# A change to a kernel

A Trainium2 kernel in raw Bass. Each change is traced through the code before it is run; then its result is given, and at the end why.

## The inputs

From the reference program:

~~~python
kernel_name = 'mk_conv_preact_d4_conv_nchw16_e4bbe3'
~~~

The reference program's inputs, by name, type and shape:

~~~text
x: float32 [16, 16, 256, 256]
L0_conv_weight: float32 [16, 16, 3, 3]
L1_conv_W1: float32 [4, 1, 3, 3]
L1_conv_b1: float32 [4]
L1_conv_Wred: float32 [1, 4, 1, 1]
L1_conv_bred: float32 [1]
L1_conv_Wspan: float32 [9, 1, 1, 1]
L1_conv_bspan: float32 [9]
L1_conv_W2: float32 [16, 64, 3, 3]
L1_conv_b2: float32 [16]
L1_conv_Weca: float32 [3]
L2_conv_w: float32 [16]
L2_conv_b: float32 [1]
~~~

## The kernel

This version passes the check below. Parts that the changes do not touch are left out, as marked.

~~~python
from contextlib import ExitStack
import concourse.bass as bass
from concourse import mybir
IMAGES, CHANNELS, SIDE = 16, 16, 256
FEATURES = 4
BLOCK = 8
BLOCKS = SIDE // BLOCK
HALF = BLOCKS // 2
GROUP = 8
PAD = SIDE + 2
PIXELS = SIDE * SIDE
PAIRS = BLOCKS // 2
P = 128
GROUPS = 4
ROW_N = CHANNELS * PAD
EULER = 2.718281828459045
XSLOTS = 2
WINDOW = 6
WINDOWS = 21
STEPS = (WINDOWS + 1) // 2
# ... lines 21 to 29 stand in the diff
             (7, 0): range(24, 26), (7, 1): range(26, 29), (7, 2): range(29, 32)}
X_STEPS = {8: range(0, 8), 9: range(8, 16)}
ADD_STEPS = {0: range(0, 3), 1: range(3, 8), 2: range(8, 13), 3: range(13, 16)}
Y_STEPS = {0: (0, 0, 2, 4), 1: (4, 6, 8, 10), 2: (10, 12, 14, 16)}
RING_T, RING_B = 16, 18
# ... lines 35 to 44 left out
def pass_table():
    upto = {(2, 2): 3, (3, 0): 5, (3, 1): 7, (3, 2): 9, (STEPS, 0): 76, (STEPS, 1): 80}
    for d in range(4, STEPS):
        for part in range(PARTS):
            upto[d, part] = 9 * (d - 3) + 3 * (part + 1)
    table, done = {}, 0
    for d in range(STEPS + 1):
        for part in range(PARTS):
# ... lines 53 to 55 left out
            done = end
# ... lines 57 to 63 left out
def build(nc, x, consts, n_scr, out):
# ... lines 65 to 69 left out
    with ctx:
        def sb(name, shape):
            return ctx.enter_context(nc.sbuf_tensor(name, shape, f32))
        def sem(name):
            return ctx.enter_context(nc.semaphore(name))
        xt = sb("xt", [P, XSLOTS * BLOCKS, PAD])
        rt = sb("rt", [P, 4, 2, GROUPS * PAD])
        near_t = sb("near_t", [P, RING_T, PAD])
        near_b = sb("near_b", [P, RING_B + 2, PAD])
        ft = [sb(f"ft{k}", [P, GROUPS, 2, PAD]) for k in range(2)]
# ... lines 80 to 86 stand in the diff
        w0s = sb("w0s", [P, 6, 32])
        same = sb("same", [P, 6, 32])
        first = sb("first", [32, PAD])
        w1 = sb("w1", [P, 3, 32])
        wq = sb("wq", [P, 32])
        wab = sb("wab", [P, 2, 2, 3, 32])
# ... lines 93 to 101 stand in the diff
        ysum, ysq = sb("ysum", [P, PAIRS]), sb("ysq", [P, PAIRS])
        mvh, gsh, tvh = sb("mvh", [P, 2]), sb("gsh", [P, 4]), sb("tvh", [P, 4])
        mvt, gst, tvt = sb("mvt", [P, 2]), sb("gst", [P, 4]), sb("tvt", [P, 4])
        rs = [sb(f"rs{k}", [P, 2]) for k in range(4)]
        nb0 = sb("nb0", [P, 1])
        sv_new, sv = sb("sv_new", [P, 4]), sb("sv", [P, 4])
# ... lines 108 to 124 left out
        vs = sb("vs", [P, SIDE])
# ... lines 126 to 128 left out
        obi = sb("obi", [P, BLOCKS])
        gm3 = sb("gm3", [P, 4])
        psum = ctx.enter_context(nc.psum_tensor("psum", [P, 8, 512], f32))
        small_h, small_t, small_l, small_y = psum[:, 1, :], psum[:, 0, :], psum[:, 5, :], psum[:, 3, 256:]
        consts_in, borders_in, const_made = sem("consts_in"), sem("borders_in"), sem("const_made")
        x_loaded = [sem(f"x_{k}_loaded") for k in range(X_SEMS)]
        x_wrapped = sem("x_wrapped")
        first_kept = sem("first_kept")
        chain = [sem("chain_head"), sem("chain_tail")]
        x_stats, x1_stats, y_squared = sem("x_stats"), sem("x1_stats"), sem("y_squared")
        stat_ready, group_ready, var_ready, rstd_ready = (
# ... lines 140 to 147 stand in the diff
        ab_summed, ab_mult, ti_made = sem("ab_summed"), sem("ab_mult"), sem("ti_made")
        nt_loaded = [sem("near_t_even_loaded"), sem("near_t_odd_loaded")]
        nb_loaded = [sem("near_b_even_loaded"), sem("near_b_odd_loaded")]
        c_summed, c_used = sem("c_summed"), sem("c_used")
        pool_ready, logit_ready, glog_ready, gexp_ready = sem("pool_ready"), sem("logit_ready"), sem("glog_ready"), sem("gexp_ready")
        wl_ready, bias2_ready = sem("wl_ready"), sem("bias2_ready")
        z_summed, z_used = sem("z_summed"), sem("z_used")
        ext_ready, ext_turned, ext_wide, lim_ready = sem("ext_ready"), sem("ext_turned"), sem("ext_wide"), sem("lim_ready")
        coef2_ready, y_summed, y_used, y_added = sem("coef2_ready"), sem("y_summed"), sem("y_used"), sem("y_added")
        gate_ready, x2_made, leaky_made = sem("gate_ready"), sem("x2_made"), sem("leaky_made")
        acc_added, means_read, vs_made = sem("acc_added"), sem("means_read"), sem("vs_made")
# ... lines 159 to 165 stand in the diff
                eng.wait_ge(on, value)
        def windows(d):
            return range(2 * d, min(2 * d + 2, WINDOWS))
        def landed(bottom, t):
            dmas = 0
            for v in range(t % 2, t + 1, 2):
                for s in windows(v % STEPS):
                    dmas += len(window_pairs(s)) + (bottom and s == 0)
            return 16 * dmas
# ... lines 175 to 189 stand in the diff
                for p in range(4):
                    for r in range(2):
                        at, row = 32 * p + 16 * r, 64 * g + 16 * p + r + 1
                        if (g, p, r) == (3, 3, 1):
                            parts += [(at, 8 * g, 7, row), (at, 8 * g + 7, 1, 0)]
                        else:
                            parts += [(at, 8 * g, 8, row)]
            return parts
        OUT_PARTS = out_parts()
        def blocks(img, b, n):
            at = (img % XSLOTS) * BLOCKS + b
            return xt[:, at:at + n, 1:SIDE + 1]
# ... lines 202 to 215 left out
        def _(sp):
# ... lines 217 to 220 left out
            for dst, src in loads:
                sp.dma_start(dst, src).then_inc(consts_in, 16)
            def load_x(n, k):
                need(sp, x_loaded[k % X_SEMS], (n * (PAIRS // X_SEMS) + k // X_SEMS) * 32)
                for b in (2 * k, 2 * k + 1):
                    src = x[n:n + 1, :, b * BLOCK:(b + 1) * BLOCK, :]
# ... lines 227 to 229 left out
            def near_top(i, d):
                t = i * STEPS + d
                sp.wait_ge(ti_made, t + 1)
                for s in windows(d):
                    for slot, pair in window_pairs(s):
                        need(sp, c_summed, i * UNITS + ((pair - RING_T) // 4 + 1 if pair >= RING_T else 0))
                        sp.dma_start(near_t[:, pair % RING_T, 1:SIDE + 1], ti[slot::4, :, s % 2, :]).then_inc(nt_loaded[t % 2], 16)
            def store_out(t, half):
                sp.wait_ge(out_made[half], (t + 1) * HALF)
                for lane, b, n, row in OUT_PARTS[half * OUT_PARTS_OF[0]:][:OUT_PARTS_OF[half]]:
                    at = (t % XSLOTS) * BLOCKS + b
                    dst = out[t:t + 1, :, row:, :]
                    sp.dma_start(bass.AP(dst.tensor, dst.offset, [[PIXELS, CHANNELS], [2 * SIDE, n], [1, SIDE]]),
                                 xt[lane:lane + CHANNELS, at:at + n, 1:SIDE + 1]).then_inc(out_stored[half], 16)
            def features(t, i, n):
                for d in range(STEPS + 1):
                    if d > 0:
                        near_top(i, d - 1)
                    if t is not None and d in OUT_STEPS:
                        store_out(t, OUT_STEPS[d])
                    if n is not None and d in X_STEPS:
                        half = int(d == max(X_STEPS))
                        need(sp, out_stored[half], i * OUT_PARTS_OF[half] * 16)
                        for k in X_STEPS[d]:
# ... lines 254 to 282 stand in the diff
            pool.wait_ge(borders_in, 32)
            def rstd(img, k, src):
                pool.wait_ge(var_ready[k], img + 1)
                nc.gpsimd.tensor_tensor(rs[k][:, :], src[:, 2:4], expo[:, :], ALU.pow).then_inc(rstd_ready[k], 1)
            def load_r(i, d):
# ... lines 288 to 296 stand in the diff
                            pool.dma_start(rt[32 * g:32 * g + 30, 2 * (t % 2) + s % 2, half, 0:GROUPS * PAD - 2],
                                           bass.AP(src.tensor, src.offset, [[ROW_N, 10], [1, 3], [1, GROUPS * PAD - 2]])
                                           ).then_inc(r_loaded[half][g // 2][t % 2], 16)
            def near_bottom(i, d):
                t = i * STEPS + d
                pool.wait_ge(fb_made, 2 * t + 2)
                for s in windows(d):
                    for slot, pair in window_pairs(s):
                        need(pool, c_summed, i * UNITS + ((pair - RING_B) // 4 + 1 if pair >= RING_B else 0))
                        kept = {0: [RING_B], 1: [1, RING_B + 1]}.get(pair, [pair % RING_B])
                        for at in kept:
                            pool.dma_start(near_b[:, at, 1:SIDE + 1], fb[t % 2][slot::4, :, s % 2, :]).then_inc(nb_loaded[t % 2], 16)
            def add_up(t, k):
                if k == 0:
                    nc.gpsimd.memset(acc[:, :], 0.0).then_inc(acc_added, 1)
                pool.wait_ge(acc_added, t * (PAIRS + 1) + k + 1)
                pool.wait_ge(y_added, t * PAIRS + k + 1)
                nc.gpsimd.tensor_tensor(acc[:, :].rearrange("p (b w) -> p b w", w=SIDE), acc[:, :].rearrange("p (b w) -> p b w", w=SIDE),
                                        blocks(t, 2 * k, 2), ALU.add).then_inc(acc_added, 1)
# ... lines 316 to 343 left out
        def _(pe):
            pe.wait_ge(consts_in, 160)
            pe.wait_ge(const_made, MADE)
            def group_stats(img, k, small, mv, mats):
                pe.wait_ge(stat_ready[k], img + 1)
                for m, mat in enumerate(mats):
                    last = nc.tensor.matmul(small[:, 2 * m:2 * m + 2], avg[:, mat, :], mv[:, :], start=True, stop=True)
# ... lines 351 to 356 stand in the diff
            def conv1(i, d, half, turn, a, g):
                t = i * STEPS + d
# ... lines 359 to 366 stand in the diff
                t = i * STEPS + d
                pe.wait_ge(fb_made, 2 * t + 2)
                need(pe, ti_made, t)
                n = len(windows(d))
                for c in range(GROUPS):
                    for g in range(GROUPS):
                        last = nc.tensor.matmul(psum[32 * c:32 * c + 32, 4 + g, 0:SIDE * n], wq[32 * g:32 * g + 32, :],
                                                fb[t % 2][32 * g:32 * g + 32, c, 0:n, :], start=True, stop=True)
                last.then_inc(q_summed, 1)
            def spans_ready(i, d, part):
                t = i * STEPS + d
                if part == 0:
                    pe.wait_ge(ft_made, 2 * t + 2)
# ... lines 380 to 382 left out
            def span(i, d, part, dx, g, c):
                t = i * STEPS + d
                n = len(windows(d))
                done = nc.tensor.matmul(psum[32 * c:32 * c + 32, 4 + g, 0:SIDE * n], wab[32 * g:32 * g + 32, int(n == 1), part, dx, :],
                                        ft[t % 2][32 * g:32 * g + 32, c, 0:n, dx:dx + SIDE], start=(dx == 0), stop=(dx == 2))
                if (dx, g, c) == (2, 1, GROUPS - 1):
                    done.then_inc(ab_summed, 1)
            def spans_conv1(i, d, part):
                half = 1 - part
# ... lines 392 to 409 left out
            def conv2(i, u, k):
# ... lines 411 to 418 left out
                for s in range(4):
                    ring, slots, kind, v = ((near_t, RING_T, 0, 2 * u + s) if s < 2 else (near_b, RING_B, 1, 2 * u + s - 2))
                    tap = (k + 3 * kind) % TAPS
                    e, dx = tap // 3, tap % 3
                    rows = 32 * s
                    at = (2 * v + e + kind) % slots
                    if kind == 1 and v == 31:
                        step = RING_B + e - at
                        last = nc.tensor.matmul(bank[rows:rows + 32, :], w2[:, kind, tap, :], ring[:, at:at + step + 1:step, dx:dx + SIDE],
                                                start=(k == 0), stop=(k == TAPS - 1))
                    elif at + 1 < slots:
                        last = nc.tensor.matmul(bank[rows:rows + 32, :], w2[:, kind, tap, :], ring[:, at:at + 2, dx:dx + SIDE],
                                                start=(k == 0), stop=(k == TAPS - 1))
                    else:
                        for j, slot in enumerate((at, 0)):
                            last = nc.tensor.matmul(bank[rows:rows + 32, SIDE * j:SIDE * (j + 1)], w2[:, kind, tap, :],
                                                    ring[:, slot, dx:dx + SIDE], start=False, stop=(k == TAPS - 1 and j == 1))
                if u == UNITS - 1 and k == TAPS - 2:
                    for d in range(3):
                        nc.tensor.matmul(bank[32:64, SIDE:2 * SIDE], w2[:, 1, 3 + d, :], near_b[:, RING_B, d:d + SIDE], start=False, stop=False)
                        nc.tensor.matmul(bank[96:128, SIDE:2 * SIDE], w2[:, 0, d, :], near_t[:, 0, d:d + SIDE], start=False, stop=False)
                if k == TAPS - 1:
                    last.then_inc(c_summed, 1)
            def head_groups(n):
                group_stats(n, 0, small_h, mvh, (0,))
            def head_bias(n):
                pe.wait_ge(w0_ready, n + 1)
                for c in range(4):
# ... lines 447 to 452 stand in the diff
                nc.tensor.matmul(small_t[:, 0:1], avg[:, 3, :], pooled[:, 0:1], start=True, stop=True).then_inc(logit_ready, 1)
            def tail_bias(t):
                pe.wait_ge(wl_ready, (t + 1) * 2)
                nc.tensor.matmul(small_l[:, 4:5], wl[:, :], ab[:, 1:2], start=True, stop=True).then_inc(bias2_ready, 1)
            def second(t, i, d, part):
                if t is not None:
                    for k in y_pairs(d, part):
                        layer2(t, k, 1)
# ... lines 461 to 464 left out
                if t is not None:
                    if (d, part) == (3, 0):
                        pe.wait_ge(y_used, (t + 1) * PAIRS)
# ... lines 468 to 472 left out
            def swap(t):
                pe.wait_ge(means_read, t + 1)
                pe.wait_ge(acc_added, (t + 1) * (PAIRS + 1))
                nc.tensor.matmul(psum[:, 3, 0:SIDE], avg[:, 2, :], acc[:, 0:SIDE], start=True, stop=False)
                nc.tensor.matmul(psum[:, 3, 0:SIDE], avg[:, 2, :], acc[:, SIDE:2 * SIDE], start=False, stop=True).then_inc(swap_summed, 1)
# ... lines 478 to 511 left out
            def layer0(n, g, part):
# ... lines 513 to 522 left out
                for dx in range(3):
                    for p in range(4):
                        for c in range(4):
                            at = (n % XSLOTS) * BLOCKS + GROUP * g + 2 * p + (part and c == 3)
                            row = 32 * ((c + part) % 4)
                            weight = w0s[row:row + 32, 3 * part + dx, :]
                            dst = psum[32 * p:32 * p + 32, 4 + c, :]
                            begin, end = part == 0 and dx == 0, part == 1 and dx == 2
                            if part and (g, p, c) == (3, 3, 3):
                                nc.tensor.matmul(dst[:, 0:SIDE], weight, xt[row:row + 32, at, dx:dx + SIDE], start=begin, stop=False)
                                last = nc.tensor.matmul(dst[:, SIDE:2 * SIDE], weight, first[:, dx:dx + SIDE], start=begin, stop=end)
                            else:
                                last = nc.tensor.matmul(dst, weight, xt[row:row + 32, at:at + 2, dx:dx + SIDE], start=begin, stop=end)
                last.then_inc((l0_begun, l0_summed)[part], 1)
            def layer2(t, k, again):
                if not again:
                    if k == 0:
                        pe.wait_ge(wl_ready, (t + 1) * 2)
                    pe.wait_ge(x2_made, t * PAIRS + k + 1)
                    need(pe, z_used, (t * PAIRS + k - 1) * 2)
                else:
                    need(pe, y_used, t * PAIRS + (k - 1 if k < 10 else k))
                nc.tensor.matmul(psum[:, y_bank(k) if again else 2 + k % 2, :], wls[:, :], blocks(t, 2 * k, 2),
                                 start=True, stop=True).then_inc((z_summed, y_summed)[again], 1)
            def middle(t, n):
                for g in range(4):
                    for part in range(2):
                        if n is not None:
                            layer0(n, g, part)
                        if t is not None:
                            if (g, part) == (0, 1):
                                for u, k in REST:
                                    conv2(t, u, k)
                            if (g, part) == (1, 0):
                                tail_logit(t)
                            if (g, part) == (2, 0):
                                group_stats(t, 2, small_t, mvt, (0,))
# ... lines 560 to 572 stand in the diff
                limits(t)
                for k in range(PAIRS):
                    layer2(t, k, 1)
                pe.wait_ge(y_used, (t + 1) * PAIRS)
                groups_y(t)
                swap(t)
            head_groups(0)
            head_bias(0)
            phases(features, middle, late)
        @block.scalar
        def _(act):
            act.wait_ge(consts_in, 160)
            act.wait_ge(const_made, MADE)
            nc.scalar.preload_act_table_set("mish")
            def top(i, d, turn):
                t = i * STEPS + d
                n = len(windows(d))
# ... lines 590 to 598 stand in the diff
                act.wait_ge(f_summed, 4 * t + turn + 1)
# ... lines 600 to 607 stand in the diff
                act.wait_ge(q_summed, t + 1)
                need(act, ti_made, t)
                nc.scalar.activation(qt[:, :, 0:n, :], psum[:, 4:8, 0:SIDE * n].rearrange("p g (s w) -> p g s w", w=SIDE),
                                     ACT.Relu, bias=bcol[:, 0:1]).then_inc(q_made, 1)
            def output(i, u):
                act.wait_ge(c_summed, i * UNITS + u + 1)
                nc.scalar.activation(psum[:, unit_bank(u), :], psum[:, unit_bank(u), :], ACT.Mish, bias=bcol[:, 2:3],
# ... lines 615 to 619 left out
            def l0_evicted(n, g):
# ... lines 621 to 624 left out
                at = (n % XSLOTS) * BLOCKS + GROUP * g
                for c in (0, 2):
                    dst = xt[:, at:at + GROUP, 1:SIDE + 1].rearrange("p (j c) w -> p c j w", c=4)
                    nc.scalar.activation(dst[:, c:c + 2, :, :], psum[:, 4 + c:6 + c, :].rearrange("p c (j w) -> p c j w", w=SIDE),
                                         ACT.Identity, bias=nb0[:, :]).then_inc(l0_used, 1)
            def wrap(n):
                for u in range(X_SEMS):
                    act.wait_ge(x_loaded[u], (n + 1) * (PAIRS // X_SEMS) * 32)
                at = (n % XSLOTS) * BLOCKS
                b = slice(at, at + BLOCKS)
                nc.scalar.activation(xt[:, b, 0:1], xt[:, b, SIDE:SIDE + 1], ACT.Copy).then_inc(x_wrapped, 1)
                nc.scalar.activation(xt[:, b, SIDE + 1:SIDE + 2], xt[:, b, 1:2], ACT.Copy).then_inc(x_wrapped, 1)
                act.wait_ge(x_wrapped, (n + 1) * 2)
                need(act, l0_summed, n * 4)
                nc.scalar.activation(first[:, :], xt[0:32, at, :], ACT.Copy).then_inc(first_kept, 1)
            def y_evicted(t, k):
                if k == 0:
                    act.wait_ge(coef2_ready, t + 1)
                act.wait_ge(y_summed, t * PAIRS + k + 1)
                need(act, y_added, t * PAIRS + k + 1 - Y_SLOTS)
                need(act, y_squared, t * PAIRS + k + 1 - Y_SLOTS)
                nc.scalar.activation(yt[:, k % Y_SLOTS, :], psum[:, y_bank(k), :],
                                     ACT.Identity, scale=inv[:, :], bias=binv[:, :]).then_inc(y_used, 1)
            def y_square(t, k):
                act.wait_ge(y_added, t * PAIRS + k + 1)
                nc.scalar.activation(yt[:, k % Y_SLOTS, :].rearrange("p (b w) -> p b w", w=SIDE), blocks(t, 2 * k, 2), ACT.Square,
                                     accum_out=ysq[:, k:k + 1]).then_inc(y_squared, 1)
            def out_blocks(t, turn):
                if turn.start == HALF:
                    act.wait_ge(coef3_ready, t + 1)
                for b in turn:
                    nc.scalar.activation(blocks(t, b, 1), blocks(t, b, 1), ACT.Identity,
                                         scale=osc[:, b:b + 1], bias=obi[:, b:b + 1]).then_inc(out_made[1], 1)
# ... lines 658 to 666 left out
            def features(t, i, n):
                for d in range(STEPS + 1):
# ... lines 669 to 679 left out
                    if n is not None and d == STEPS - 1:
                        wrap(n)
            def middle(t, n):
                for g in range(4):
                    if n is not None:
                        l0_evicted(n, g)
                    if t is not None:
                        if g == 0:
                            outputs(t, REST)
                        if g == 1:
                            act.wait_ge(gate_ready, t + 1)
# ... lines 691 to 703 stand in the diff
                    if k >= 2:
                        y_square(t, k - 2)
                y_square(t, PAIRS - 2)
                y_square(t, PAIRS - 1)
                out_blocks(t, range(HALF, BLOCKS))
# ... lines 709 to 711 left out
        def _(dve):
# ... lines 713 to 716 left out
            dve.wait_ge(const_made, MADE)
            linked = [0, 0]
            HEAD, TAIL = 0, 1
            def link(side, ins):
                linked[side] += 1
                ins.then_inc(chain[side], 1)
                dve.wait_ge(chain[side], linked[side])
            def second_moment(k, src, dst):
                V.tensor_copy(dst[:, 0:1], src[:, 0:1])
                V.scalar_tensor_tensor(out=dst[:, 1:2], in0=src[:, 0:1], scalar=src[:, 0:1], in1=src[:, 1:2],
                                       op0=ALU.mult, op1=ALU.add).then_inc(stat_ready[k], 1)
            def aggregate(side, img, done, bn, dst):
                dve.wait_ge(done, (img + 1) * PAIRS)
                link(side, V.bn_aggr(dst, bn[:, :, :].rearrange("p a b -> p (a b)")))
            def group_rstd(side, img, k, sets):
                small, gs, tv = ((small_h, gsh, tvh), (small_t, gst, tvt))[side]
                dve.wait_ge(group_ready[k], img + 1)
                link(side, V.tensor_copy(gs[:, 0:2 * sets], small[:, 0:2 * sets]))
                for s in range(sets):
                    last = V.scalar_tensor_tensor(out=tv[:, s:s + 1], in0=gs[:, 2 * s:2 * s + 1], scalar=gs[:, 2 * s:2 * s + 1],
                                                  in1=gs[:, 2 * s + 1:2 * s + 2], op0=ALU.mult, op1=ALU.subtract)
                link(side, last)
                V.tensor_scalar(tv[:, 2:2 + sets], tv[:, 0:sets], -1.0, 1e-5, ALU.mult, ALU.add).then_inc(var_ready[k], 1)
                dve.wait_ge(rstd_ready[k], img + 1)
            def inverted(i, d, part):
                t = i * STEPS + d
                n = len(windows(d))
                src = psum[:, 4:8, 0:SIDE * n].rearrange("p g (s w) -> p g s w", w=SIDE)
                product = qt[:, :, 0:n, :]
                dve.wait_ge(ab_summed, 2 * t + part + 1)
                if part == 0:
                    dve.wait_ge(q_made, t + 1)
                    V.tensor_tensor(product, src, product, ALU.mult).then_inc(ab_mult, 1)
                else:
# ... lines 751 to 753 left out
                    V.tensor_tensor(ti[:, :, 0:n, :], src, product, ALU.add).then_inc(ti_made, 1)
            def x_moments(n, k):
                dve.wait_ge(x_loaded[k % X_SEMS], (n * (PAIRS // X_SEMS) + k // X_SEMS + 1) * 32)
                V.bn_stats(bnx[:, k, :], blocks(n, 2 * k, 2)).then_inc(x_stats, 1)
            def head_moments(n):
                aggregate(HEAD, n, x_stats, bnx, mvh[:, :])
                V.scalar_tensor_tensor(out=mvh[:, 1:2], in0=mvh[:, 0:1], scalar=mvh[:, 0:1], in1=mvh[:, 1:2],
                                       op0=ALU.mult, op1=ALU.add).then_inc(stat_ready[0], 1)
            def head_weights(n):
                group_rstd(HEAD, n, 0, 1)
                V.scalar_tensor_tensor(out=w0s[:, :, :], in0=w0[:, :, :], scalar=rs[0][:, 0:1], in1=same[:, :, :],
                                       op0=ALU.mult, op1=ALU.add).then_inc(w0_ready, 1)
# ... lines 766 to 793 left out
            def z_extremes(t, k):
                dve.wait_ge(z_summed, t * PAIRS + k + 1)
                V.tensor_reduce(mnmx[:, 0, k:k + 1], psum[:, 2 + k % 2, :], AX.X, ALU.max).then_inc(z_used, 1)
                V.tensor_reduce(mnmx[:, 1, k:k + 1], psum[:, 2 + k % 2, :], AX.X, ALU.min).then_inc(z_used, 1)
            def limits(t):
# ... lines 799 to 805 left out
                for r in range(BLOCK):
                    last = V.tensor_copy(ext_r[:, CHANNELS * r:CHANNELS * (r + 1)], ext_c[:, :])
# ... lines 808 to 841 left out
            def y_sums(t):
# ... lines 843 to 845 left out
                V.tensor_scalar(vs[:, :], psum[:, 3, 0:SIDE], gm3[:, 1:2], None, ALU.add).then_inc(vs_made, 1)
                dve.wait_ge(vs_made, t + 1)
            def y_dots(t, begin, end):
                for at in range(begin, end):
                    last = V.scalar_tensor_tensor(out=junk[at % 8].rearrange("p (b w) -> p b w", b=1), in0=blocks(t, at, 1), scalar=gm3[:, 0:1],
# ... lines 851 to 854 left out
            def y_gates(t):
                link(TAIL, V.tensor_scalar(dots[:, :], dots[:, :], 0.0, None, ALU.is_gt))
                V.tensor_scalar(osc[:, :], dots[:, :], rs[3][:, 0:1], 1.0, ALU.mult, ALU.add)
                V.tensor_scalar(obi[:, :], dots[:, :], gm3[:, 2:3], None, ALU.mult).then_inc(coef3_ready, 1)
                dve.wait_ge(coef3_ready, t + 1)
            def out_blocks(t, begin, end):
                for b in range(begin, end):
                    V.tensor_scalar(blocks(t, b, 1), blocks(t, b, 1), osc[:, b:b + 1], obi[:, b:b + 1],
                                    ALU.mult, ALU.add).then_inc(out_made[0], 1)
            def features(t, i, n):
                for d in range(STEPS + 1):
# ... lines 866 to 895 left out
                    if n is not None:
                        for k in X_STEPS.get(d - 1, ()):
                            x_moments(n, k)
                        if d == STEPS - 1:
                            head_moments(n)
                if n is not None:
                    head_bias(n)
            def l0_moments(n, g):
# ... lines 904 to 909 stand in the diff
                        for k in range(4):
                            z_extremes(t, k)
                    if n is not None:
                        l0_moments(n, g)
                    if t is not None:
                        if g == 0:
                            tail_pool(t)
                            tail_gate(t)
                        if g == 1:
                            tail_weights(t)
# ... lines 920 to 932 stand in the diff
                for k in range(PAIRS):
                    y_added_up(t, k)
                y_moments(t)
                y_groups(t)
                y_sums(t)
                y_dots(t, 0, BLOCKS)
                y_gates(t)
                out_blocks(t, 0, HALF)
            for k in range(PAIRS):
                x_moments(0, k)
            head_moments(0)
            head_weights(0)
            head_bias(0)
            phases(features, middle, late)
def _weights(L0, W1, b1, Wred, bred, Wspan, bspan, W2, b2, Weca, w, b):
    import numpy as np
    c = {}
    w0 = np.zeros((P, 6, 32), np.float32)
    same = np.zeros((P, 6, 32), np.float32)
    w1 = np.zeros((P, 3, 32), np.float32)
# ... lines 953 to 959 stand in the diff
        bcol[16 * r:16 * r + 16, 2] = b2
    for row in range(0, P, 32):
        for part in range(2):
            for r_in in range(2):
                for r_out in range(2):
# ... lines 965 to 967 left out
                    for dx in range(3):
                        at, to = row + 16 * r_in, 16 * r_out
                        w0[at:at + 16, 3 * part + dx, to:to + 16] = L0[:, :, 2 - dy, 2 - dx].T
                        if dy == 1 and dx == 1:
                            same[at:at + 16, 3 * part + dx, to:to + 16] = np.eye(CHANNELS)
    def paired(f, l, last):
        slot, par = divmod(l - 1 if last else l + 1, 2)
        return 8 * f + 4 * par + slot
    for g in range(GROUPS):
# ... lines 977 to 983 stand in the diff
                for last in range(2):
# ... lines 985 to 991 stand in the diff
                            if 0 <= l + dy - 1 < BLOCK:
                                wab[at + 4 * (l + dy - 1) + f, last, 0, dx, m] = Wspan[3 * dy + dx, 0, 0, 0]
                                wab[at + 4 * (l + dy - 1) + f, last, 1, dx, m] = bspan[3 * dy + dx]
            for rest in range(8):
                for f2 in range(FEATURES):
                    wq[at + 8 * f + rest, 8 * f2 + rest] = Wred[0, f, 0, 0]
    for e in range(2):
        for par in range(2):
            for r in range(2):
                dy = 2 * e + par - r
                if 0 <= dy < 3:
                    for a in range(4):
                        for g in range(4):
                            for f in range(FEATURES):
                                k = ((a * 4 + f) * 2 + par) * 4 + g
                                for dx in range(3):
                                    top = 4 * a + g
# ... lines 1009 to 1015 stand in the diff
            for r2 in range(BLOCK):
                for c2 in range(CHANNELS):
                    k, m = 16 * r + ch, 16 * r2 + c2
                    if ch // 2 == c2 // 2:
                        avg[k, 0, m] = 1 / 16
                    if ch // 2 == ((c2 + 8) % 16) // 2:
                        avg[k, 1, m] = 1 / 16
                    if ch == (c2 + 8) % 16:
                        avg[k, 2, m] = 1.0
                    if abs(ch - c2) <= 1:
# ... lines 1026 to 1030 left out
def kernel(x, L0_conv_weight, L1_conv_W1, L1_conv_b1, L1_conv_Wred, L1_conv_bred, L1_conv_Wspan, L1_conv_bspan,
# ... lines 1032 to 1045 left out
    n_scr = nc.dram_tensor("normalised", [SIDE + 2, ROW_N], f32, kind="Internal").ap()
# ... lines 1047 to 1050 left out
~~~

## The check

Each version is built for the chip and then run in the instruction-level simulator with its race detector on. The run must end, and the outputs must be finite and agree with the reference within bounds. A version can fail by a data race, a semaphore race, a deadlock, NaN or inf, wrong values, a read of memory that it has not written, or a refusal by the build. The simulator fills memory that was never written with NaN and refuses most reads of bytes that still belong to an earlier tile.

## Change 1, to the kernel above

~~~diff
--- before.py
+++ after.py
@@ -21,9 +21,7 @@
 PARTS = 3
 Y_SLOTS = 4
 X_SEMS = 8
-N_SLOTS = 4
-N_PARTS = 8
-N_ORDER = (3, 4, 5, 7, 0, 1, 2, 6)
+X1_DMAS = (4, 4, 4, 6)
 OUT_STEPS = {6: 0, 7: 1}
 OUT_PARTS_OF = (16, 17)
 OUT_TURNS = {(6, 0): range(16, 18), (6, 1): range(18, 21), (6, 2): range(21, 24),
@@ -80,7 +78,6 @@
         fb = [sb(f"fb{k}", [P, GROUPS, 2, SIDE]) for k in range(2)]
         ti = sb("ti", [P, GROUPS, 2, SIDE])
         qt = sb("qt", [P, GROUPS, 2, SIDE])
-        n_stage = near_t[:, :, :].rearrange("p (a b) w -> p a b w", a=N_SLOTS)
         yt = sb("yt", [P, Y_SLOTS, 512])
         junk = [yt[:, k // 2, SIDE * (k % 2):SIDE * (k % 2 + 1)] for k in range(2 * Y_SLOTS)]
         w0 = sb("w0", [P, 6, 32])
@@ -93,9 +90,11 @@
         w2 = sb("w2", [P, 2, TAPS, 32])
         wl = sb("wl", [P, P])
         wls = sb("wls", [P, P])
-        avg = sb("avg", [P, 4, P])
+        avg = sb("avg", [P, 5, P])
         ident = sb("ident", [P, P])
-        bcol = sb("bcol", [P, 6])
+        bcol = sb("bcol", [P, 13])
+        mix = sb("mix", [P, 8])
+        scale1, bias1 = sb("scale1", [P, GROUPS]), sb("bias1", [P, 3, GROUPS])
         zero = sb("zero", [P, 129])
         expo = sb("expo", [P, 2])
         bnx, bn1 = (sb(n, [P, PAIRS, 6]) for n in ("bnx", "bn1"))
@@ -140,8 +139,9 @@
             [sem(f"{n}_{k}") for k in range(4)] for n in ("stat_ready", "group_ready", "var_ready", "rstd_ready"))
         w0_ready, bias0_ready, nb0_ready = sem("w0_ready"), sem("bias0_ready"), sem("nb0_ready")
         l0_begun, l0_summed, l0_used = sem("l0_begun"), sem("l0_summed"), sem("l0_used")
-        n_coef, n_made = sem("n_coef"), sem("n_made")
-        n_stored = [sem(f"n_{k}_stored") for k in range(N_SLOTS)]
+        mix_ready, mix_spread, coef1_ready = sem("mix_ready"), sem("mix_spread"), sem("coef1_ready")
+        x1_stored = [sem(f"x1_{g}_stored") for g in range(4)]
+        mean_made, mean_stored, mean_in = sem("mean_made"), sem("mean_stored"), sem("mean_in")
         r_loaded = [[[sem(f"r_{h}_{turn}_{k}_loaded") for k in range(2)] for turn in range(2)] for h in ("top", "bottom")]
         f_summed, ft_made, fb_made = sem("f_summed"), sem("ft_made"), sem("fb_made")
         q_summed, q_made = sem("q_summed"), sem("q_made")
@@ -159,7 +159,7 @@
         swap_summed, coef3_ready = sem("swap_summed"), sem("coef3_ready")
         out_made = [sem("out_top_made"), sem("out_bottom_made")]
         out_stored = [sem("out_top_stored"), sem("out_bottom_stored")]
-        MADE = 7
+        MADE = 8
         R_DMAS = 2
         def need(eng, on, value):
             if value > 0:
@@ -175,15 +175,11 @@
         LANDED = [[landed(bottom, t) for t in range(IMAGES * STEPS)] for bottom in (False, True)]
         def loaded(t):
             return 16 * R_DMAS * sum(len(windows(v % STEPS)) for v in range(t % 2, t + 1, 2))
-        def landed_n(img, j):
-            dmas = [sum(len(n_parts(k, p)) for p in range(4)) for k in N_ORDER]
-            place = range(j % N_SLOTS, N_PARTS, N_SLOTS)
-            return 16 * (img * sum(dmas[m] for m in place) + sum(dmas[m] for m in place if m <= j))
-        def n_parts(k, p):
-            row = 64 * (k // 2) + 16 * p + 8 * (k % 2) + 1
-            if k == N_PARTS - 1 and p == 3:
-                return [(0, 32, 0, 3, row), (0, 16, 3, 1, row + 6), (16, 16, 3, 1, 0)]
-            return [(0, 32, 0, 4, row)]
+        def x1_parts(g, p):
+            row = 64 * g + 16 * p + 1
+            if (g, p) == (3, 3):
+                return [(0, 32, 0, 7, row), (0, 16, 7, 1, row + 14), (16, 16, 7, 1, 0)]
+            return [(0, 32, 0, 8, row)]
         def out_parts():
             parts = []
             for g in range(4):
@@ -254,29 +250,43 @@
                             load_x(n, k)
             def middle(t, n):
                 if n is not None:
-                    for j, k in enumerate(N_ORDER):
-                        sp.wait_ge(n_made, n * N_PARTS + j + 1)
+                    at = (n % XSLOTS) * BLOCKS
+                    for g in range(4):
+                        sp.wait_ge(l0_used, (n * 4 + g + 1) * 2)
                         for p in range(4):
-                            for lane, lanes, b, chunks, row in n_parts(k, p):
+                            for lane, lanes, b, chunks, row in x1_parts(g, p):
                                 dst = n_scr[row + 1:row + 2, :]
-                                sp.dma_start(bass.AP(dst.tensor, dst.offset, [[PAD, lanes], [2 * ROW_N, chunks], [1, PAD]]),
-                                             n_stage[32 * p + lane:32 * p + lane + lanes, j % N_SLOTS, b:b + chunks, :]
-                                             ).then_inc(n_stored[j % N_SLOTS], 16)
+                                first_b = at + GROUP * g + b
+                                sp.dma_start(bass.AP(dst.tensor, dst.offset + 1, [[PAD, lanes], [2 * ROW_N, chunks], [1, SIDE]]),
+                                             xt[32 * p + lane:32 * p + lane + lanes, first_b:first_b + chunks, 1:SIDE + 1]
+                                             ).then_inc(x1_stored[g], 16)
+                    sp.wait_ge(mean_made, (n + 1) * 2)
+                    for row in (0, SIDE + 1):
+                        dst = n_scr[row:row + 1, :]
+                        sp.dma_start(bass.AP(dst.tensor, dst.offset + 1, [[PAD, CHANNELS], [1, SIDE]]), vs[0:CHANNELS, :]).then_inc(mean_stored, 16)
+                    sp.wait_ge(mean_stored, (n + 1) * 32)
+                    for lane, column in ((30, 0), (31, SIDE - 1)):
+                        for g in range(GROUPS):
+                            src = n_scr[0:1, g * GROUPS * PAD + 1:]
+                            sp.dma_start(rt[32 * g + lane:32 * g + lane + 1, :, :, column::PAD],
+                                         bass.AP(src.tensor, src.offset, [[0, 8], [PAD, GROUPS], [1, 1]])).then_inc(mean_in, 16)
             def late(t):
                 for half in range(2):
                     store_out(t, half)
             for k in range(PAIRS):
                 load_x(0, k)
             sp.wait_ge(const_made, MADE)
-            for row in (0, SIDE + 1):
-                sp.dma_start(n_scr[row, :].rearrange("(p w) -> p w", w=129), zero[0:ROW_N // 129, :]).then_inc(borders_in, 16)
+            sp.dma_start(n_scr[0:SIDE, :].rearrange("(p two) w -> p (two w)", two=2), rt[:, :, :, :].rearrange("p a b w -> p (a b w)")).then_inc(borders_in, 16)
+            sp.dma_start(n_scr[SIDE:SIDE + 2, :].rearrange("(p two) w -> p (two w)", two=2),
+                         rt[0:1, :, :, :].rearrange("p a b w -> p (a b w)")).then_inc(borders_in, 16)
+            sp.wait_ge(borders_in, 32)
             phases(features, middle, late)
             for half in range(2):
                 sp.wait_ge(out_stored[half], IMAGES * OUT_PARTS_OF[half] * 16)
         @block.gpsimd
         def _(pool):
             fills = [(zero[:, :], 0.0), (expo[:, :], -0.5), (euler[:, :], EULER), (ft[0][:, :, :, :], 0.0), (ft[1][:, :, :, :], 0.0),
-                     (near_t[:, :, :], 0.0), (near_b[:, :, :], 0.0)]
+                     (near_t[:, :, :], 0.0), (near_b[:, :, :], 0.0), (rt[:, :, :, :], 0.0)]
             for k, (tile, value) in enumerate(fills):
                 nc.gpsimd.memset(tile, value).then_inc(const_made, 1)
                 pool.wait_ge(const_made, k + 1)
@@ -288,9 +298,11 @@
                 t = i * STEPS + d
                 need(pool, f_summed, 4 * (t - 1))
                 for half in (1, 0):
-                    if d < 2:
-                        for j in ((range(3, 6), range(0, 3))[half] if d == 0 else range(6, N_PARTS)):
-                            pool.wait_ge(n_stored[j % N_SLOTS], landed_n(i, j))
+                    if d == 0:
+                        for g in ((0, 3), (1, 2))[half]:
+                            pool.wait_ge(x1_stored[g], (i + 1) * X1_DMAS[g] * 16)
+                        if half == 0:
+                            pool.wait_ge(mean_stored, (i + 1) * 32)
                     for g in range(GROUPS):
                         for s in windows(d):
                             src = n_scr[half * (SIDE // 2) + WINDOW * s:half * (SIDE // 2) + WINDOW * s + 10, g * GROUPS * PAD:]
@@ -351,6 +363,9 @@
                 last.then_inc(group_ready[k], 1)
             def conv1_ready(i, d, half, turn):
                 t = i * STEPS + d
+                if d == 0:
+                    pe.wait_ge(coef1_ready, i + 1)
+                    pe.wait_ge(mean_in, (i + 1) * 2 * GROUPS * 16)
                 pe.wait_ge(r_loaded[half][turn][t % 2], loaded(t))
                 need(pe, ft_made, 2 * t + (turn if half == 0 else 0))
                 need(pe, fb_made, 2 * t + (2 if half == 0 else turn))
@@ -359,8 +374,8 @@
                 n = len(windows(d))
                 kind = 0 if half == 0 else n == 1 and 2 or 1
                 row = 32 * (2 * turn + a)
-                done = nc.tensor.matmul(psum[32 * g:32 * g + 32, a, 0:SIDE * n], w1[row:row + 30, kind, :],
-                                        rt[row:row + 30, 2 * (t % 2):2 * (t % 2) + n, half, g * PAD:g * PAD + SIDE], start=True, stop=True)
+                done = nc.tensor.matmul(psum[32 * g:32 * g + 32, a, 0:SIDE * n], w1[row:row + 32, kind, :],
+                                        rt[row:row + 32, 2 * (t % 2):2 * (t % 2) + n, half, g * PAD:g * PAD + SIDE], start=True, stop=True)
                 if (a, g) == (1, GROUPS - 1):
                     done.then_inc(f_summed, 1)
             def reduce(i, d):
@@ -447,6 +462,9 @@
                     for k in range(6):
                         last = nc.tensor.matmul(small_h[32 * c:32 * c + 32, 8:9], w0s[0:32, k, :], gsh[0:32, 0:1], start=(k == 0), stop=(k == 5))
                 last.then_inc(bias0_ready, 1)
+            def head_mix(n):
+                pe.wait_ge(mix_ready, n + 1)
+                nc.tensor.matmul(small_h[:, 16:24], avg[:, 4, :], mix[:, :], start=True, stop=True).then_inc(mix_spread, 1)
             def tail_logit(t):
                 pe.wait_ge(ti_made, (t + 1) * STEPS)
                 pe.wait_ge(pool_ready, t + 1)
@@ -560,13 +578,21 @@
                             if g == 3:
                                 layer2(t, 2 * part, 0)
                                 layer2(t, 2 * part + 1, 0)
-                if n is not None:
-                    group_stats(n, 1, small_h, mvh, (0,))
                 if t is not None:
                     if n is not None:
                         pe.wait_ge(l0_used, (n + 1) * 8)
                     tail_bias(t)
-                    for k in range(4, PAIRS):
+                    layer2(t, 4, 0)
+                    layer2(t, 5, 0)
+                if n is not None:
+                    group_stats(n, 1, small_h, mvh, (0,))
+                if t is not None:
+                    layer2(t, 6, 0)
+                    layer2(t, 7, 0)
+                if n is not None:
+                    head_mix(n)
+                if t is not None:
+                    for k in range(8, PAIRS):
                         layer2(t, k, 0)
             def late(t):
                 extremes_turned(t)
@@ -590,9 +616,11 @@
                 act.wait_ge(f_summed, 4 * t + turn + 3)
                 if turn == 0:
                     need(act, ab_summed, 2 * (t - 1))
-                nc.scalar.activation(ft[t % 2][:, 2 * turn:2 * turn + 2, 0:n, 1:SIDE + 1],
-                                     psum[:, 0:2, 0:SIDE * n].rearrange("p a (s w) -> p a s w", w=SIDE),
-                                     ACT.Mish, bias=bcol[:, 3:4]).then_inc(ft_made, 1)
+                for a in range(2):
+                    g = 2 * turn + a
+                    last = nc.scalar.activation(ft[t % 2][:, g, 0:n, 1:SIDE + 1], psum[:, a, 0:SIDE * n].rearrange("p (s w) -> p s w", w=SIDE),
+                                                ACT.Mish, scale=scale1[:, g:g + 1], bias=bias1[:, 0, g:g + 1])
+                last.then_inc(ft_made, 1)
             def bottom(i, d, turn):
                 t = i * STEPS + d
                 n = len(windows(d))
@@ -600,8 +628,11 @@
                 if turn == 0 and t > 1:
                     act.wait_ge(q_summed, t - 1)
                     act.wait_ge(nb_loaded[t % 2], LANDED[1][t - 2])
-                nc.scalar.activation(fb[t % 2][:, 2 * turn:2 * turn + 2, 0:n, :], psum[:, 0:2, 0:SIDE * n].rearrange("p a (s w) -> p a s w", w=SIDE),
-                                     ACT.Mish, bias=bcol[:, 5 if n == 1 else 4:6 if n == 1 else 5]).then_inc(fb_made, 1)
+                for a in range(2):
+                    g = 2 * turn + a
+                    last = nc.scalar.activation(fb[t % 2][:, g, 0:n, :], psum[:, a, 0:SIDE * n].rearrange("p (s w) -> p s w", w=SIDE),
+                                                ACT.Mish, scale=scale1[:, g:g + 1], bias=bias1[:, 2 if n == 1 else 1, g:g + 1])
+                last.then_inc(fb_made, 1)
             def reduced(i, d):
                 t = i * STEPS + d
                 n = len(windows(d))
@@ -691,13 +722,6 @@
                         for k in ((), range(0, 4), range(4, 9), range(9, PAIRS))[g]:
                             nc.scalar.activation(blocks(t, 2 * k, 2), blocks(t, 2 * k, 2),
                                                  ACT.Identity, scale=ad[:, 0:1], bias=ad[:, 1:2]).then_inc(x2_made, 1)
-                if n is not None:
-                    act.wait_ge(n_coef, n + 1)
-                    for j, k in enumerate(N_ORDER):
-                        if j >= N_SLOTS:
-                            act.wait_ge(n_stored[j % N_SLOTS], landed_n(n, j - N_SLOTS))
-                        nc.scalar.activation(n_stage[:, j % N_SLOTS, :, 1:SIDE + 1], blocks(n, 4 * k, 4),
-                                             ACT.Identity, scale=sv_new[:, 2:3], bias=sv_new[:, 3:4]).then_inc(n_made, 1)
             def late(t):
                 for k in range(PAIRS):
                     y_evicted(t, k)
@@ -904,6 +928,23 @@
                 for k in range(4 * g, 4 * g + 4):
                     dve.wait_ge(l0_used, (n * 4 + g + 1) * 2)
                     V.bn_stats(bn1[:, k, :], blocks(n, 2 * k, 2)).then_inc(x1_stats, 1)
+            def head_coefs(n):
+                group_rstd(HEAD, n, 1, 1)
+                V.tensor_copy(sv_new[:, 2:3], rs[1][:, 0:1])
+                link(HEAD, V.scalar_tensor_tensor(out=sv_new[:, 3:4], in0=gsh[:, 0:1], scalar=-1.0, in1=rs[1][:, 0:1],
+                                                  op0=ALU.mult, op1=ALU.mult))
+                V.tensor_scalar(mix[:, 0:4], bcol[:, 9:13], rs[1][:, 0:1], None, ALU.mult)
+                V.tensor_scalar(mix[:, 4:8], bcol[:, 9:13], sv_new[:, 3:4], None, ALU.mult).then_inc(mix_ready, 1)
+                for part in range(2):
+                    V.tensor_scalar(vs[0:CHANNELS, P * part:P * (part + 1)], zero[0:CHANNELS, 0:P], gsh[0:CHANNELS, 0:1], None,
+                                    ALU.add).then_inc(mean_made, 1)
+            def head_columns(n):
+                dve.wait_ge(mix_spread, n + 1)
+                V.tensor_copy(scale1[:, :], small_h[:, 16:20])
+                for kind in range(3):
+                    last = V.tensor_scalar(bias1[:, kind, :], small_h[:, 20:24], bcol[:, 6 + kind:7 + kind], bcol[:, 3 + kind:4 + kind],
+                                           ALU.mult, ALU.add)
+                last.then_inc(coef1_ready, 1)
             def middle(t, n):
                 for g in range(4):
                     if t is not None and g == 3:
@@ -920,13 +961,19 @@
                 if n is not None:
                     aggregate(HEAD, n, x1_stats, bn1, sv_new[:, 0:2])
                     second_moment(1, sv_new, mvh)
-                    group_rstd(HEAD, n, 1, 1)
-                    V.tensor_copy(sv_new[:, 2:3], rs[1][:, 0:1])
-                    V.scalar_tensor_tensor(out=sv_new[:, 3:4], in0=gsh[:, 0:1], scalar=-1.0, in1=rs[1][:, 0:1],
-                                           op0=ALU.mult, op1=ALU.mult).then_inc(n_coef, 1)
                 if t is not None:
                     tail_bias(t)
-                    for k in range(4, PAIRS):
+                    z_extremes(t, 4)
+                    z_extremes(t, 5)
+                if n is not None:
+                    head_coefs(n)
+                if t is not None:
+                    z_extremes(t, 6)
+                    z_extremes(t, 7)
+                if n is not None:
+                    head_columns(n)
+                if t is not None:
+                    for k in range(8, PAIRS):
                         z_extremes(t, k)
                     limits(t)
             def late(t):
@@ -953,7 +1000,8 @@
     wq = np.zeros((P, 32), np.float32)
     wab = np.zeros((P, 2, 2, 3, 32), np.float32)
     w2 = np.zeros((P, 2, TAPS, 32), np.float32)
-    bcol = np.zeros((P, 6), np.float32)
+    bcol = np.zeros((P, 13), np.float32)
+    bcol[np.arange(CHANNELS), 9 + np.arange(CHANNELS) // GROUPS] = 1.0
     bcol[:, 0] = bred[0]
     bcol[:, 1] = b[0]
     for r in range(BLOCK):
@@ -977,7 +1025,9 @@
         at = 32 * g
         for f in range(FEATURES):
             for l in range(BLOCK):
-                bcol[at + 4 * l + f, 3] = b1[f]
+                bcol[at + 4 * l + f, 3], bcol[at + 4 * l + f, 6] = b1[f], W1[f].sum()
+                for edge in range(2):
+                    w1[at + 30 + edge, 0, 4 * l + f] = W1[f, 0, :, 2 * edge].sum()
                 for dy in range(3):
                     for dx in range(3):
                         w1[at + 3 * (l + dy) + dx, 0, 4 * l + f] = W1[f, 0, dy, dx]
@@ -985,7 +1035,9 @@
                     if not last <= l < BLOCK - 1 + last:
                         continue
                     m = paired(f, l, last)
-                    bcol[at + m, 4 + last] = b1[f]
+                    bcol[at + m, 4 + last], bcol[at + m, 7 + last] = b1[f], W1[f].sum()
+                    for edge in range(2):
+                        w1[at + 30 + edge, 1 + last, m] = W1[f, 0, :, 2 * edge].sum()
                     for dy in range(3):
                         for dx in range(3):
                             w1[at + 3 * (l + dy) + dx, 1 + last, m] = W1[f, 0, dy, dx]
@@ -1009,7 +1061,9 @@
                                     w2[k, 0, 3 * e + dx, 16 * r:16 * r + 16] = W2[:, 4 * top + f, dy, dx]
                                     bottom = (4 * g + a - 1) % CHANNELS
                                     w2[k, 1, 3 * e + dx, 16 * r:16 * r + 16] = W2[:, 4 * bottom + f, dy, dx]
-    avg = np.zeros((P, 4, P), np.float32)
+    avg = np.zeros((P, 5, P), np.float32)
+    for ch in range(CHANNELS):
+        avg[ch, 4, 32 * (ch % GROUPS):32 * (ch % GROUPS) + 32] = 1.0
     wl = np.zeros((P, P), np.float32)
     for r in range(BLOCK):
         for ch in range(CHANNELS):
~~~

### Trace

1. The diff in order.
   - Constants: `N_*` leave and `X1_DMAS = (4, 4, 4, 6)` arrives.
   - SBUF: `n_stage`, an alias of `near_t`, leaves. `avg` and `bcol` widen; `mix`, `scale1` and `bias1` are new.
   - Semaphores: six leave, ten arrive. `MADE` becomes 8.
   - SP: `x1_parts` stores raw `xt` to `n_scr`, `vs` is stored as border rows, and means go into `rt` lanes 30 and 31. `n_scr` is zeroed from `rt`.
   - Pool: an eighth memset, and new waits in `load_r`.
   - PE: `conv1` takes 32 rows, `head_mix` is new, and the `layer2` calls are reordered.
   - ACT: per-bank Mish with scale and bias; the normalising pass leaves.
   - DVE: `head_coefs` and `head_columns` are new, and the `z_extremes` calls are reordered.
   - Host: edge weights, weight sums and a spreading matrix.

2. Algebra. Normalised x1 is `x1*rstd - mean*rstd`, so a zero border there is a raw border equal to the mean. Bias is `sum(W)*(-mean*rstd) + b1`, which `bias1` forms from `small_h[:, 20:24]`, `bcol[:, 6+kind]` and `bcol[:, 3+kind]`. Rows 0 and 257 hold the mean in columns 1..256. Columns 0 and 257 remain zero, and lane 30 at output column 0 adds `mean*sum_dy W[dy,0]`; lane 31 at column 255 does so for dx=2. Are corners counted twice? No: the border row's column 0 is zero and the edge lane counts all three dy. The sums agree.

3. Channel mapping. `conv1` reads lane group G = 2*turn+a at column group g, which is channel 4G+g, into partitions 32g of bank a. `avg[ch,4,32*(ch%4)...]` and `bcol[ch, 9+ch//4]` send channel 4G+g to block g, column G. ACT uses column `g = 2*turn+a`. It matches. Rows of `mix` above 15 are zero because `bcol` is zero there.

4. Scratch rows. Group g covers `n_scr` rows 64g+2 to 64g+65. For (3,3), row = 241 gives 242..255 by 7 chunks, then row 256 from lanes 0..15 and row 1 from lanes 16..31. DMA counts are 4, 4, 4 and 3+3 = 6, as `X1_DMAS` says. A lane step of PAD over 32 lanes reaches the next row at lane 16, since 16*258 = 4128 = ROW_N.

5. Do the `load_r` waits cover its reads? Half 1 at d=0 reads rows 128..143, in g 1 and 2, and waits for (1,2). Half 0 reads rows 0..15: row 0 is the mean, row 1 belongs to g=3, the rest to g=0; it waits for (0,3) and `mean_stored`. At the last window half 1 reads 248..257, after all those waits. Middle windows lie between. No row is missed.

6. Initial contents. `rt` has 4*2*1032 = 8256 elements per partition, two scratch rows. 128 partitions fill rows 0..255, and one partition fills 256 and 257. `rt` is the eighth memset and SP waits for 8. Pool waits `borders_in` 32 before loading `rt`, and SP waits too before any later store. Matmul columns end at 3*258+256 = 1030, the load width; lanes 30 and 31 are zero from the memset. Every read byte is written.

7. Mean DMAs. `column::PAD` gives four positions for 0 (0,258,516,774) and for 255 (255,...,1029), times 8 slots: 32 elements against 8*4*1 in the source. The existing load also pairs differently shaped access patterns of equal count. Eight DMAs give 128, and PE waits `(i+1)*2*GROUPS*16` = 128 for i=0, 256 for i=1, 2048 for i=15. The stride costs one descriptor per element, as the Trainium skill page on DMA says, which is slow but legal.

8. Reuse of scratch and `rt`. Could image n's stores overtake image n-1's `load_r` reads? SP waits `l0_used`, which ACT raises after `l0_summed` of PE's `layer0(n)`. PE issued that after `conv1` had waited for every `r_loaded`, and PE matmuls complete in order by the Trainium skill's PSUM page. Mean writes to lanes 30 and 31 are held by the same chain, and they do not overlap lanes 0..29.

9. `xt` sources. The store for g waits `(n*4+g+1)*2`, both ACT writes of that group: values 2, 4, 6, 8. Later overwriting of slot n by the x2 pass comes after features(n), whose loads required all `x1_stored`. The removed ACT waits guarded only the alias of `near_t`, which no longer exists.

10. `vs` is shared. `head_coefs` writes it with two increments, and SP waits `(n+1)*2`. Can `y_sums` overwrite it while the mean stores read? `y_sums` follows `swap`, after `y_used` for all pairs, whose last `y_pairs` belong to d=2; DVE has by then waited `ab_summed` at d=0, which follows conv1, `mean_in` and SP's `mean_stored` wait. Earlier `y_dots` reads precede on the same DVE queue, and `link(TAIL, last)` makes DVE wait for them.

11. New DVE dependencies. `gsh` is completed through `link` before `sv_new[:, 3:4]`, and that through `link` before `mix`. `mix_ready` is on the later `mix` write. PE `head_mix` waits for it, and DVE waits `mix_spread` before reading bank 1. conv1, the next visible bank 1 writer, waits `coef1_ready`. So bank 1 has no open overlap. The next write of `scale1` comes after `ab_summed` for the last step, which implies `ft_made` and `fb_made`.

12. Does the interleaving block? PE: tail bias, pairs 4 and 5, group stats, 6 and 7, mix, 8 onward. DVE: stats, tail bias, z4, z5, coefs, z6, z7, columns. Pair 5 needs z up to 3; pair 6 needs z4; pair 7 needs z5, done before `head_coefs`. Group stats need `stat_ready[1]`, raised before tail bias. Pair 8 needs z6, before `head_columns`. Last, pair 15 needs z13. No cycle appears; Pool's hidden order around rstd is not printed. With t None only the head path remains, in order.

13. Space. The visible large tensors: `xt` 66048, `rt` 33024, near tiles 37152, `ft` and `fb` 32896, `ti`, `qt`, `yt` 24576 make 193696 bytes. Weights, the new `avg` (2560), `ident`, `zero`, `bnx` and `bn1` bring about 206000, and `vs` and `acc` about 209100 against about 212800. Growth is 512+28+32+16+48 = 636 bytes. Hidden small tensors prevent a total, so a small risk stays. Semaphores grow by four.

14. Operands. Two `[P,1]` scalars from `bcol` share fp32, a PSUM input is used once per DVE instruction, and K=32 rows start at multiples of 32. Two Mish instructions with the increment on the second rely on ScalarE's strict FIFO.

15. Weighing: no fault follows from the printed lines. The riskiest access is the mean DMA into `rt` lanes 30 and 31 of all slots, closed by `pe.wait_ge(mean_in, (i + 1) * 2 * GROUPS * 16)` ahead and by SP's `l0_used` wait behind. The remaining doubts are space and unseen lines. The forecast is a pass.

Verdict before the run: it passes the check (chance of passing: 82 in 100).

### Result

The version was refused by the build.

~~~text
ValueError: Your last dimension for rt ap.ap=[[8256, 1], [258, 32]] isn't contiguous! This results in O(n) DMAs for 1 element each. Fix or silence with `dma_start(..., allow_slow_non_contiguous=True)` or `with nc.allow_non_contiguous_dma(reason=...)`, which add [1, 1] padding
  line 211, in build: @block.sync
  line 283, in _: phases(features, middle, late)
  line 203, in phases: middle(None, 0)
  line 271, in middle: sp.dma_start(rt[32 * g + lane:32 * g + lane + 1, :, :, column::PAD],
~~~

## Trying a fix

The message belongs to the `mean_in` DMA. Its destination slice `column::PAD` keeps four single elements per 1032-wide slot. Over 4*2 slots this merges into 32 elements stepping 258 in one partition of 8256, exactly `[[8256, 1], [258, 32]]`; no run exceeds one element. Trace step 7 saw this stride but called it slow and legal. The added `column::PAD` line is the fault. A repair must deliver the same means in contiguous rows. `zero` and unused partitions of `vs` can build rows that are zero except in one column; `gsh` holds each channel's mean at partitions 32 and 64 too. Two more scratch rows then let each lane be filled whole, 8 runs of 1032. A cure by engine writes would also touch lanes 0 to 29. The other printed DMAs end in unit steps.

~~~diff
--- before.py
+++ after.py
@@ -262,13 +262,15 @@
                                              ).then_inc(x1_stored[g], 16)
                     sp.wait_ge(mean_made, (n + 1) * 2)
-                    for row in (0, SIDE + 1):
+                    for row, lane, shift in ((0, 0, 1), (SIDE + 1, 0, 1), (SIDE + 2, 32, 0), (SIDE + 3, 64, 0)):
                         dst = n_scr[row:row + 1, :]
-                        sp.dma_start(bass.AP(dst.tensor, dst.offset + 1, [[PAD, CHANNELS], [1, SIDE]]), vs[0:CHANNELS, :]).then_inc(mean_stored, 16)
-                    sp.wait_ge(mean_stored, (n + 1) * 32)
-                    for lane, column in ((30, 0), (31, SIDE - 1)):
+                        sp.dma_start(bass.AP(dst.tensor, dst.offset + shift, [[PAD, CHANNELS], [1, SIDE]]),
+                                     vs[lane:lane + CHANNELS, :]).then_inc(mean_stored, 16)
+                    sp.wait_ge(mean_stored, (n + 1) * 64)
+                    for edge in range(2):
                         for g in range(GROUPS):
-                            src = n_scr[0:1, g * GROUPS * PAD + 1:]
-                            sp.dma_start(rt[32 * g + lane:32 * g + lane + 1, :, :, column::PAD],
-                                         bass.AP(src.tensor, src.offset, [[0, 8], [PAD, GROUPS], [1, 1]])).then_inc(mean_in, 16)
+                            lane = 32 * g + 30 + edge
+                            src = n_scr[SIDE + 2 + edge:SIDE + 3 + edge, g * GROUPS * PAD:]
+                            sp.dma_start(rt[lane:lane + 1, :, :, :].rearrange("p a b w -> p (a b) w"),
+                                         bass.AP(src.tensor, src.offset, [[ROW_N, 1], [0, 8], [1, GROUPS * PAD]])).then_inc(mean_in, 16)
             def late(t):
                 for half in range(2):
@@ -278,6 +280,6 @@
             sp.wait_ge(const_made, MADE)
             sp.dma_start(n_scr[0:SIDE, :].rearrange("(p two) w -> p (two w)", two=2), rt[:, :, :, :].rearrange("p a b w -> p (a b w)")).then_inc(borders_in, 16)
-            sp.dma_start(n_scr[SIDE:SIDE + 2, :].rearrange("(p two) w -> p (two w)", two=2),
-                         rt[0:1, :, :, :].rearrange("p a b w -> p (a b w)")).then_inc(borders_in, 16)
+            sp.dma_start(n_scr[SIDE:SIDE + 4, :].rearrange("(p two) w -> p (two w)", two=2),
+                         rt[0:2, :, :, :].rearrange("p a b w -> p (a b w)")).then_inc(borders_in, 16)
             sp.wait_ge(borders_in, 32)
             phases(features, middle, late)
@@ -303,5 +305,5 @@
                             pool.wait_ge(x1_stored[g], (i + 1) * X1_DMAS[g] * 16)
                         if half == 0:
-                            pool.wait_ge(mean_stored, (i + 1) * 32)
+                            pool.wait_ge(mean_stored, (i + 1) * 64)
                     for g in range(GROUPS):
                         for s in windows(d):
@@ -936,4 +938,10 @@
                 V.tensor_scalar(mix[:, 0:4], bcol[:, 9:13], rs[1][:, 0:1], None, ALU.mult)
                 V.tensor_scalar(mix[:, 4:8], bcol[:, 9:13], sv_new[:, 3:4], None, ALU.mult).then_inc(mix_ready, 1)
+                for lane, column in ((32, 0), (64, SIDE - 1)):
+                    rows = slice(lane, lane + CHANNELS)
+                    begin = int(column == 0)
+                    V.tensor_copy(vs[rows, column:column + 1], gsh[rows, 0:1])
+                    V.tensor_copy(vs[rows, begin:begin + P], zero[rows, 0:P])
+                    V.tensor_copy(vs[rows, begin + P:begin + SIDE - 1], zero[rows, 0:P - 1])
                 for part in range(2):
                     V.tensor_scalar(vs[0:CHANNELS, P * part:P * (part + 1)], zero[0:CHANNELS, 0:P], gsh[0:CHANNELS, 0:1], None,
@@ -1098,5 +1106,5 @@
         arrays[name + "_dram"] = a
         consts[name] = nc.dram_tensor(name + "_dram", a.shape, f32, kind="ExternalInput").ap()
-    n_scr = nc.dram_tensor("normalised", [SIDE + 2, ROW_N], f32, kind="Internal").ap()
+    n_scr = nc.dram_tensor("normalised", [SIDE + 4, ROW_N], f32, kind="Internal").ap()
     out = nc.dram_tensor("out_dram", [IMAGES, CHANNELS, SIDE, SIDE], f32, kind="ExternalOutput").ap()
     build(nc, x_ap, consts, n_scr, out)
~~~

Every patched DMA ends in a unit-step run of 256 or 1032 elements, so the refusal should go. Four stores make 64 per image, matched in both `mean_stored` waits; `mean_in` stays at 128. The new `vs` writes are disjoint and precede the `mean_made` increments in DVE order. No SBUF is added. The first refusal stopped the build early, so faults in races or values may still be hidden. A pass is more likely than not. Chance of passing: 69 in 100.

The patched version passed the check.

The run confirms that the rebuilt mean path passes; it was not run on a chip. The patch cures the fault, at the price of two scratch rows, two stores and six copies per image, and Pool's wait now covers edge rows that `load_r` never reads. Corrections: contiguous rows were not the only repair the build would take, since its message also offers `allow_slow_non_contiguous=True`, which was not tried; `rt[0:2, ...]` has 8256-element runs; `gsh` holds means of two-channel groups (`ch // 2 == c2 // 2`); `y_sums` writes all of `vs[:, :]`.

## Why change 1 failed

The rule comes from the build's message: in a raw Bass kernel like this one, a strided last dimension of a DMA's access pattern, as for `rt` here, is refused, unless slow patterns are explicitly allowed. The Trainium skill's DMA page gives the cost behind it, one descriptor per element. Before the change no means were loaded into `rt`; its printed load ended in a unit-step run, `[1, GROUPS * PAD - 2]`, so the rule was kept there.

On a chip. The build refuses this version, so no program exists and nothing reaches a chip.

The trace in hindsight. Step 7 is the step that failed. It had the right line and even the cost, then closed with "slow but legal". The skill page states the cost and advises a contiguous last dimension; a cost is no proof that the builder accepts the pattern, so legality was assumed.

The step also leaned on the existing load, "differently shaped access patterns of equal count". That load ends in `[1, GROUPS * PAD - 2]` against a unit-step slice, and the stores end in `[1, SIDE]`. In the printed DMAs that can be compared, only the `mean_in` DMA has a strided last dimension, and neither switch stands near it. That contrast was visible before the run.

Step 14 holds for the compute operands but left out the DMA operands. Step 15 carried the assumption on: "no fault follows from the printed lines" is false, because the refused slice is printed, and the step weighed that DMA for its order alone. Step 9 has a smaller slip that did not decide the run: the removed `act.wait_ge(n_coef, n + 1)` guarded the read of `sv_new`, not the alias of `near_t`, and that read left with the normalising pass. The space figures of step 13, 193696 and 636 bytes, recount correctly, and so do the element and semaphore counts of step 7.

To carry over. When a change to a raw Bass kernel adds a DMA whose access pattern may skip elements in its last dimension, for example through a slice such as `column::PAD`, fold both access patterns and look at the last step: if it skips elements and no non-contiguous switch is given, this builder refuses it. A note that a pattern is slow does not settle that it is accepted.
